# A change to a kernel

A Trainium2 kernel in raw Bass. Each change is traced through the code before it is run; then its result is given, and at the end why.

## The inputs

From the reference program:

~~~python
kernel_name = 'mk_adj_resnorm_d1_adj_r2_fb550d'
_drawn_inputs = setup_inputs
def setup_inputs(seed: int=0):
    np.random.seed(seed)
    _w = jnp.asarray
    def _rec_inputs():
        import jax
        import jax.numpy as jnp
        _gk = jax.random.key(seed)
        x = 7.22e-05 + 1 * jax.random.normal(jax.random.fold_in(_gk, 1), (2048, 512), jnp.float32)
        _w = (1.0 + jnp.arange(2048, dtype=jnp.float32)) ** (-0.5)
        _w = _w / _w.mean()
        _pij = jnp.clip(0.000976562 * _w[:, None] * _w[None, :], 0.0, 1.0)
        _a = jax.random.uniform(jax.random.fold_in(_gk, 2), (2048, 2048)) < _pij
        _a = jnp.logical_or(_a, jnp.swapaxes(_a, -1, -2))
        _a = jnp.logical_or(_a, jnp.eye(2048, dtype=bool))
        _af = _a.astype(jnp.float32)
        _d = jnp.maximum(_af.sum(-1), 1.0) ** (-0.5)
        _af = _af * _d[..., :, None] * _d[..., None, :]
        adj = _af
        return (x, adj)
    x, adj = _rec_inputs()
    def _L0_gnn_setup():
        import jax, jax.numpy as jnp
        import numpy as np
        N = 4096
        D = 512
        def adjacent_mat(adj):
            adj = adj + jnp.eye(adj.shape[0], dtype=adj.dtype)
            deg = jnp.sum(adj, axis=1)
            dinv = jnp.where(deg > 0, deg ** (-0.5), 0.0).astype(adj.dtype)
            return dinv[:, None] * adj * dinv[None, :]
        key = jax.random.key(seed)
        k1, k2 = jax.random.split(key)
        x = jax.random.normal(k1, (N, D), dtype=jnp.float32)
        Coefficient2 = 1e-08 * jnp.ones((N, N), dtype=jnp.float32)
        A = jax.random.uniform(k2, (N, N), dtype=jnp.float32)
        return {'x': x, 'Coefficient2': Coefficient2, 'A': A}
    _L0_gnn_all = _L0_gnn_setup()
    _L0_gnn_in = {k: v for k, v in _L0_gnn_all.items() if k in ()}
    del _L0_gnn_all
    return {'x': x, 'adj': adj}
def setup_inputs(seed=0):
    import zlib
    import numpy as np
    out = dict(_drawn_inputs(seed))
    spreads = {}
    factors = {}
    for name, (base, spread) in spreads.items():
        noise = np.random.default_rng([zlib.crc32(name.encode()), seed]).standard_normal(out[name].shape)
        drawn = base * np.exp(spread * noise) if base else spread * noise
        out[name] = jnp.asarray(drawn.astype(out[name].dtype))
    for name, factor in factors.items():
        out[name] = (out[name] * factor).astype(out[name].dtype)
    return out
~~~

## The kernel

This version passes the check below. Parts that the changes do not touch are left out, as marked.

~~~python
def build(nc, x, adj, out):
    from contextlib import ExitStack
    import concourse.bass as bass
    from concourse import mybir
    F32, F32R = mybir.dt.float32, mybir.dt.float32r
    ALU = mybir.AluOpType
    ACT = mybir.ActivationFunctionType
    AXIS = mybir.AxisListType
    P = 128
    N, D = x.shape
    NB = N // P
    G = 4
    NR = NB - G
    CB = 4
    NC = NB // CB
    S = 32
    NS = P // S
    SLOTS = 6
    KEPT = 4
    HALVED = 5
    FIRST_LOW = [5, 6, 8]
    F = 4
    PANEL = NB * P * F
    LOT = G * P * F
    EPS = 1e-5
    TINY = 1e-30
    REST = [4, 5, 6, 7, 8, 1, 9, 2, 10, 3, 11]
    H = D // 2
    HK = NB // 2
    PAIRS = NB // 2
    KK = [4, 5, 6, 7, 0, 1, 2, 3]
    EARLY_TURNS = {NB - 4: 1, NB - 3: 1, NB - 2: 1}
    ON_FLY = 5
    B11, T1, T2, T3, T4, B21, B22 = range(7)
    TURNED = [m for i in range(PAIRS) for m in (i, i + HK)]
    HALVES = [2, 3, 2, 2, 2, 3, 3, 3, 1]
    LATE = 26
    PRODUCTS = [("a11", B11), ("s1", T1), ("s2", T2), ("s4", B22), ("s3", T3), ("a12", B21), ("a22", T4)]
    RING = 4
# ... lines 40 to 44 left out
    scratch = nc.dram_tensor("turned_rows", [NB, 2, P, CB, 2 * P], F32, kind="Internal").ap()
    scratch_tiles = scratch.rearrange("m e (s b) t g -> m e t b s g", b=S)
    ctx = ExitStack()
    with ctx:
        place = [1152]
        def at(name, shape, dt, offset):
            return nc.alloc_sbuf_tensor_at(name, shape, dt, offset=offset)
        def room(size):
            offset = place[0]
            place[0] += -(-size // 32) * 32
            return offset
        def sb(name, shape, dt):
            size = F
            for n in shape[1:]:
                size *= n
            return at(name, shape, dt, room(size))
        def sem(name):
            return ctx.enter_context(nc.semaphore(name))
# ... lines 63 to 68 left out
        store_lo = at("store_lo", [P, NB, NR - 1, P], F32R, store_at)
# ... lines 70 to 73 left out
        col_acc = sb("col_acc", [P, NB - 1, P], F32)
        c0_at = room(PANEL)
        c0 = at("c0", [P, NB, P], F32, c0_at)
        c0_lo = at("c0_lo", [P, NB, P], F32R, c0_at)
        lots_at = room(KEPT * 2 * LOT)
        lots_s, lots_r = [[at(f"lots_{name}{j}", [P, n, 2, G, P], dt, where) for j, (n, where) in
                           enumerate(((KEPT, lots_at), (SLOTS - KEPT, w_hi_at + PANEL)))]
                          for name, dt in (("s", F32), ("r", F32R))]
        SLOT = HK * P * F
        strips_late = at("strips_late", [P, NS, 2, P], F32, w_hi_at)
        turned_late = at("turned_late", [P, CB, 2, P], F32, w_hi_at + SLOT)
        strips = [at(f"strips{e}", [P, NS, 2, P], F32, early_at + (1 + e) * SLOT) for e in range(2)]
        turned = [at(f"turned{e}", [P, CB, 2, P], F32, early_at + (3, 0)[e] * SLOT) for e in range(2)]
        zs_at = early_at + 4 * SLOT
        z_top = at("z_top", [P, D], F32, zs_at)[:]
        z_bot = at("z_bot", [P, D], F32, zs_at + D * F)[:]
        ze_at = zs_at + 2 * D * F
        w_next = at("w_next", [P, NB, P], F32R, ze_at)
        Z_PLACE = [2, 3, 4, 1, 0]
        z_early, z_early_r = [at(f"z_early{name}", [P, ON_FLY, 3, CB, P], dt, ze_at)
                              for name, dt in (("", F32), ("_r", F32R))]
        assert ze_at + ON_FLY * 3 * CB * P * F <= place[0]
        def z_part(c, b, n, h, rounded=True):
            if c < ON_FLY and b in (B11, B21, B22):
                q = (B11, B21, B22).index(b)
                of = (z_early_r if rounded else z_early)[:, Z_PLACE[c], q:q + n]
                return of.rearrange("p n (h a) c -> p n h a c", h=2)[:, :, h]
            if c < ON_FLY:
                p, q = REST[c], b - T1
            elif b in (T2, T3, T4):
                p, q = KK[c] + HK, b - T2
            else:
                p, q = KK[c], (B11, T1, B21, B22).index(b)
            of = (store_lo if rounded else store)[:, CB * q:CB * q + CB * n, p - 1]
            return of.rearrange("p (n h a) c -> p n h a c", n=n, h=2)[:, :, h]
        def slot_pair(name, where):
            return at(name, [P, HK, P], F32, where)[:], at(f"{name}_r", [P, HK, P], F32R, where)[:]
        u_hi_at = u_lo_at - NB * D * F
        sides = [
            {"a11": early_at + SLOT, "a21": early_at + 2 * SLOT, "a22": early_at, "s1": early_at + 3 * SLOT,
             "a11_lo": u_hi_at, "a12": u_hi_at + SLOT, "s2": u_hi_at + 2 * SLOT, "s4": u_hi_at + 3 * SLOT},
            {"a11": u_hi_at + 4 * SLOT, "a21": u_hi_at + 5 * SLOT, "a22": u_hi_at + 6 * SLOT,
             "s1": u_hi_at + 7 * SLOT, "a11_lo": u_lo_at + 4 * SLOT, "a12": u_lo_at + 5 * SLOT,
             "s2": u_lo_at + 6 * SLOT, "s4": u_lo_at + 7 * SLOT}]
        side_f, side_r = [], []
        for e, of in enumerate(sides):
            pairs = {name: slot_pair(f"{name}_{e}", where) for name, where in of.items()}
            side_f.append({name: pair[0] for name, pair in pairs.items()})
            side_r.append({name: pair[1] for name, pair in pairs.items()})
            side_f[e]["s3"], side_r[e]["s3"] = pairs["a21"]
        ring = [at(f"ring{r}", [P, HK, P], F32R, where)[:] for r, where in
                enumerate((w_hi_at + PANEL, w_hi_at + PANEL + SLOT, u_lo_at, u_lo_at + SLOT))]
        xy = [at(f"xy{e}", [P, 2, D], F32, u_lo_at + (2 + e) * SLOT) for e in range(2)]
# ... lines 127 to 136 left out
        dinv = sb("dinv", [P, NB], F32)
        dinv_half = sb("dinv_half", [P, NB], F32)
        stats = sb("stats", [P, 2, 6], F32)
        mean_var = sb("mean_var", [P, 2, 2], F32)
        minus_mean = sb("minus_mean", [P, 2], F32)
        var_eps = sb("var_eps", [P, 2], F32)
        rstd = sb("rstd", [P, 2], F32)
        ps = ctx.enter_context(nc.psum_tensor("ps", [P, 8, CB * P], F32))
        acc_last = [ps[:, m] for m in range(G)]
        acc_first = ps[:, G]
        idle = ps[:, G + 1, 0:P]
        csum = ps[:, G + 1]
        tp = [ps[:, n].rearrange("p (b c) -> p b c", c=P) for n in (G + 2, G + 3)]
        parked = [ps[:, m].rearrange("p (b c) -> p b c", c=P) for m in range(G)]
        acc_rest = [ps[:, G + 3], csum, ps[:, G + 2]]
        acc_x = [ps[:, 0, 0:H], ps[:, 1, 0:H]]
        acc_y, acc_z = ps[:, 2, 0:H], ps[:, 3, 0:H]
        s_const = sem("constants_made")
        s_ident = sem("ident_made")
        s_in = [sem(f"step_loaded{k}") for k in range(NB)]
        s_half = [sem(f"step_half_loaded{k}") for k in range(1, HALVED)]
        s_tail = [sem(f"row_tail_loaded{k}") for k in range(1, HALVED)]
        s_in0 = [sem(f"step0_part_loaded{h}") for h in range(3)]
        s_tm0 = sem("row0_mirrored_in_psum")
        s_x = [sem(f"x_loaded{k}") for k in range(NB)]
        s_tc = sem("cols_transposed")
        s_add = sem("row_chunk_added")
        s_c0 = sem("col0_chunk_stored")
        s_d0 = sem("col0_diag_added")
        s_diag = sem("store_diag_added")
        s_diagl = sem("lot_diag_added")
        s_tm = sem("row_mirrored_in_psum")
# ... lines 169 to 195 left out
        s_kept = [sem(f"turned_stored{e}") for e in range(2)]
        s_zt = sem("z_top_made")
        s_zb = sem("z_bottom_made")
        s_zd = sem("z_difference_made")
        s_zh = sem("z_hi_ready")
        s_zl = sem("z_lo_ready")
        s_u8 = sem("first_u_tiles_done")
        s_raw = {name: [sem(f"{name}_loaded{e}") for e in range(2)] for name in ("a11", "a12", "a21", "a22")}
        s_sum = sem("sum_made")
        s_s3 = sem("third_sum_made")
        s_hi2 = sem("hi2_ready")
        s_lo2 = sem("lo2_ready")
        s_mm2 = sem("product_done")
        s_x2 = [sem(f"x2_loaded{e}") for e in range(2)]
        s_c = sem("product_added")
        s_stat = sem("stats_made")
        s_var = sem("var_made")
        s_mean = sem("minus_mean_made")
        s_veps = sem("var_eps_made")
        s_rstd = sem("rstd_made")
        s_sub = sem("mean_subtracted")
        s_y = sem("y_normalised")
        s_out = [sem(f"out_stored{e}") for e in range(2)]
        block = ctx.enter_context(nc.Block())
        def slot_of(k):
            return KEPT + k if k < SLOTS - KEPT else k % KEPT
        def lot(k, lots, part):
            j = slot_of(k)
            return lots[0][:, j, part] if j < KEPT else lots[1][:, j - KEPT, part]
        def lot_sum(k):
            return lot(k, lots_s, 0)
        def lot_lo(k):
            return lot(k, lots_r, 0)
        def lot_hi(k):
            return lot(k, lots_r, 1)
        def row(k, b0, b1):
            if b1 == 1:
                return c0[:, 0:1]
            if b0 >= NR:
                return lot_sum(k)[:, b0 - NR:b1 - NR]
            return store[:, k, b0 - 1:b1 - 1]
        def col(k, b0, b1):
            if k == NB - 2:
                return col_slots[2][:, NB - 5:NB - 4]
            return c0[:, b0:b1] if k == 0 else col_slots[(k - 1) % 3][:, b0 - k - 1:b1 - k - 1]
        def chunks_of(k):
            if k == 0:
                return [(0, 1), (1, 5), (5, 9), (9, NR), (NR, NB)]
            return [(b, min(b + CB, NR)) for b in range(k, NR, CB)] + [(max(k, NR), NB)]
        def chunk_at(k):
            return sum(len(chunks_of(j)) for j in range(k))
        def mirrors_of(k):
            parts = [(i, max(b0, k + 1), b1) for i, (b0, b1) in enumerate(chunks_of(k)) if b1 > k + 1]
            return parts[-1:] + parts[:-1]
        def mirror_at(k):
            return sum(len(mirrors_of(j)) for j in range(1, min(k, NR)))
        MIRRORS = mirror_at(NR)
        FIRST = chunks_of(0)[1:]
        FIRST = [(0, FIRST[0][1])] + FIRST[1:]
        def first_group(k):
            return next(n for n, (b0, b1) in enumerate(FIRST) if b0 <= k < b1)
        def near_chunk(k):
            return chunk_at(k) + next(i for i, (b0, b1) in enumerate(chunks_of(k)) if b0 <= k + 1 < b1) + 1
        def last_part(k):
            return (max(k + 2, NR), NB) if k + 2 < NB else None
        def main_part(k):
            return (k + 2, NR) if k + 2 < NR else None
        def last_parts(k):
            return sum(last_part(j) is not None for j in range(k))
        def main_parts(k):
            return sum(main_part(j) is not None for j in range(k))
        def done_by(k):
            if k < 1 or k >= NR:
                return (G + 1) * max(k, 0)
            return (G + 1) * k - (2 if k < 3 else 3 if k < 8 else G + 1)
        def bank_of(k, i):
            return i % 2 if k < 2 else 0
        def hi_of(n):
            return w_next if n == 1 else w_hi[:, (n + 1) % 2 if n == 0 else n % 2]
        def parts_after(n):
            if n < ON_FLY:
                return n, True, True
            c = ON_FLY + (n - ON_FLY) // 2
            return c, (n - ON_FLY) % 2 == 0, (n - ON_FLY) % 2 == 1
        def source_of(m):
            if m >= NR:
                return acc_last[m - NR]
            return acc_first if m == 0 else acc_rest[REST.index(m) % 3]
        def strips_of(h):
            return strips[h % 2] if h < LATE else strips_late
        def turned_of(h):
            return turned[h % 2] if h < LATE else turned_late
        SUMS = ["s1", "s2", "s4"]
        def low_of(j):
            i, (name, _) = j // 7, PRODUCTS[j % 7]
            return side_r[i % 2]["a11_lo" if name == "a11" else name]
        def raw_of(j):
            i, (name, _) = j // 7, PRODUCTS[j % 7]
            return side_f[i % 2][name]
        LAST = 7 * PAIRS
        @block.sync
        def _(sp):
            def load_first():
                for h, (b0, b1) in enumerate(((1, 5), (5, NR), (NR, NB))):
                    sp.dma_start(c0[:, b0:b1], a_cols[0, :, b0:b1]).then_inc(s_in0[h], 16)
                    if h == 0:
                        sp.dma_start(c0[:, 0:1], a_rows[0, :, 0:1]).then_inc(s_in0[h], 16)
                    sp.dma_start(row(0, b0, b1), a_rows[0, :, b0:b1]).then_inc(s_in0[h], 16)
                sp.dma_start(u_x[:, 0], x_rows[0]).then_inc(s_x[0], 16)
            def load_step(k):
                early = s_half[k - 1] if k < HALVED else s_in[k]
                if k < HALVED:
                    sp.dma_start(row(k, k, k + CB), a_rows[k, :, k:k + CB]).then_inc(early, 16)
                elif k < NR:
                    sp.dma_start(store[:, k, k - 1:NR - 1], a_rows[k, :, k:NR]).then_inc(early, 16)
                if k < NB - 1:
# ... lines 312 to 315 left out
                    if k < HALVED:
                        sp.dma_start(row(k, k + CB, NR), a_rows[k, :, k + CB:NR]).then_inc(s_tail[k - 1], 16)
                    if b < NB:
                        sp.dma_start(col(k, b, NB), a_cols[k, :, b:NB]).then_inc(s_in[k], 16)
# ... lines 320 to 324 left out
            def load_strips(h):
                m, e = TURNED[h // 2], h % 2
                for s in (0, 2, 1, 3):
                    sp.dma_start(strips_of(h)[S * s:S * s + S].rearrange("p u g c -> p u (g c)"),
                                 a_strips[m, e, s]).then_inc(s_strip[e], 16)
            def keep_turned(h):
                m, e = TURNED[h // 2], h % 2
                sp.wait_ge(s_turn, 2 * h + 2)
                sp.dma_start(scratch[m, e], turned_of(h).rearrange("p t g c -> p t (g c)")).then_inc(s_kept[e], 16)
            def load_side(i, name):
                e, (row2, half) = i % 2, (int(name[1]) - 1, int(name[2]) - 1)
                done = {"a11": 1, "a12": 6, "a21": 5, "a22": 7}[name]
                if i >= 2:
                    sp.wait_ge(s_mm2, 7 * (i - 2) + done)
                    if name == "a11":
                        sp.wait_ge(s_s3, i - 1)
                for t in range(CB):
                    sp.dma_start(side_f[e][name][S * t:S * t + S].rearrange("p (s g) c -> p s (g c)", s=NS),
                                 scratch_tiles[i + HK * row2, half, t]).then_inc(s_raw[name][e], 16)
            def load_x(i):
                e = i % 2
                if i >= 2:
                    sp.wait_ge(s_out[e], 32 * (i // 2))
                for r in range(2):
                    sp.dma_start(xy[e][:, r], x_rows[i + HK * r]).then_inc(s_x2[e], 16)
            def store_out(i, r):
                sp.wait_ge(s_y, 2 * i + r + 1)
                sp.dma_start(out_rows[i + HK * r], xy[i % 2][:, r]).then_inc(s_out[i % 2], 16)
            load_first()
            for k in range(1, NB):
# ... lines 355 to 398 left out
        def _(pool):
# ... lines 400 to 408 left out
            def accumulate(k, b0, b1, signal):
                nc.gpsimd.tensor_tensor(col_acc[:, b0 - 1:b1 - 1], col_acc[:, b0 - 1:b1 - 1], row(k, b0, b1),
                                        ALU.add).then_inc(signal, 1)
            def invert_root(k):
                pool.wait_ge(s_safe, k + 1)
                nc.gpsimd.tensor_tensor(deg_pow[:, k:k + 1], deg_safe[:, k:k + 1], mhalf[:],
                                        ALU.pow).then_inc(s_pow, 1)
                pool.wait_ge(s_pow, k + 1)
                pool.wait_ge(s_pos, k + 1)
                nc.gpsimd.tensor_tensor(dinv[:, k:k + 1], deg_pow[:, k:k + 1], deg_pos[:, k:k + 1],
                                        ALU.mult).then_inc(s_dinv, 1)
            for k in range(NB):
                invert_root(k)
                if k >= 1 and main_part(k):
                    pool.wait_ge(s_ul, k + 1)
                    pool.wait_ge(s_wlo, k + 1)
                    accumulate(k, *main_part(k), s_cb)
                if k + 1 < NB - 1:
                    pool.wait_ge(s_add, near_chunk(k + 1))
                    pool.wait_ge(s_ca, last_parts(k + 1))
                    pool.wait_ge(s_cb, main_parts(k + 1))
                    pool.wait_ge(s_near, k + 1)
                    accumulate(k + 1, k + 2, k + 3, s_near)
                if 1 <= k < NR:
                    diag = store[:, k, k - 1]
                    nc.gpsimd.tensor_tensor(diag, diag, ident2[:], ALU.add).then_inc(s_diag, 1)
            def z_difference(c, out_, a, b, op):
                nc.gpsimd.tensor_tensor(z_part(c, out_, 1, 1, False)[:, 0], a, b, op).then_inc(s_zd, 1)
            def half_of(z, h):
                return z[:, h * H:h * H + H].rearrange("p (a c) -> p a c", c=P)
            def rest_low(n):
                tiles = slice(NB - CB, NB)
                pool.wait_ge(s_hi, NC * n + NC)
                nc.gpsimd.tensor_tensor(store_lo[:, tiles, REST[n] - 1], store[:, tiles, REST[n] - 1],
                                        hi_of(n)[:, tiles], ALU.subtract).then_inc(s_lop, 1)
            def third_sum(i):
                f = side_f[i % 2]
                pool.wait_ge(s_sum, 3 * i + 2)
                nc.gpsimd.tensor_tensor(f["s3"], f["a11"], f["a21"], ALU.subtract).then_inc(s_s3, 1)
            pool.wait_ge(s_cb, main_parts(NB))
            pool.wait_ge(s_near, NB - 1)
            rest_low(1)
            rest_low(2)
            for n in range(len(REST)):
# ... lines 453 to 455 left out
                if top:
                    pool.wait_ge(s_zt, c + 1)
                    z_difference(c, T1, half_of(z_top, 1), half_of(z_top, 0), ALU.subtract)
                if bottom:
                    pool.wait_ge(s_zb, c + 1)
                    z_difference(c, T3, half_of(z_bot, 1), half_of(z_top, 1), ALU.subtract)
                    pool.wait_ge(s_zd, 4 * c + 2)
                    z_difference(c, T2, z_part(c, T3, 1, 1, False)[:, 0], half_of(z_top, 0), ALU.add)
                    pool.wait_ge(s_zd, 4 * c + 3)
                    z_difference(c, T4, half_of(z_bot, 0), z_part(c, T2, 1, 1, False)[:, 0], ALU.subtract)
                if n == 0:
                    rest_low(3)
                elif 2 <= n < len(REST) - 2:
                    rest_low(n + 2)
            def rstd_of(q):
                j = q % 2
                if q < 2 * PAIRS - 2:
                    pool.wait_ge(s_var, q + 1)
                    nc.gpsimd.tensor_scalar(minus_mean[:, j:j + 1], mean_var[:, j, 0:1], -1.0, None,
                                            ALU.mult).then_inc(s_mean, 1)
                    nc.gpsimd.tensor_scalar(var_eps[:, j:j + 1], mean_var[:, j, 1:2], EPS, None,
                                            ALU.add).then_inc(s_veps, 1)
                pool.wait_ge(s_veps, q + 1)
                nc.gpsimd.tensor_tensor(rstd[:, j:j + 1], var_eps[:, j:j + 1], mhalf[:], ALU.pow).then_inc(s_rstd, 1)
            for i in range(PAIRS):
                if i + 1 < PAIRS:
                    third_sum(i + 1)
                for r in range(2):
                    rstd_of(2 * i + r)
        @block.tensor
        def _(pe):
            def passes(out_, hi, lo, mov_hi, mov_lo, first, last, onto=False):
                nc.tensor.matmul(out_, hi, mov_hi, start=first, stop=False, skip_group_check=onto)
                nc.tensor.matmul(out_, hi, mov_lo, start=False, stop=False, skip_group_check=onto)
                return nc.tensor.matmul(out_, lo, mov_hi, start=False, stop=last, skip_group_check=onto)
            def keep_busy(n):
                for _ in range(n):
                    nc.tensor.transpose(idle, ident[:], ident[:])
            def first_step():
                for i, (b0, b1) in enumerate(chunks_of(0)):
                    if i == 2:
                        keep_busy(19)
                    if i in (0, 2, 4):
                        pe.wait_ge(s_in0[i // 2], 48 if i == 0 else 32)
                    if i >= 2:
                        pe.wait_ge(s_add, i - 1)
                    for b in range(b0, b1):
                        last = nc.tensor.transpose(tp[i % 2][:, b - b0], c0[:, b], ident[:])
                    last.then_inc(s_tc, 1)
                    if i >= 2:
                        mirror_first(i - 1)
                mirror_first(NC)
            def mirror_first(i):
                b0, b1 = chunks_of(0)[i]
                pe.wait_ge(s_add, i + 1)
                for b in range(b0, b1):
                    last = nc.tensor.transpose(parked[i - 1][:, b - b0], row(0, b, b + 1)[:, 0], ident[:])
                last.then_inc(s_tm0, 1)
            def transpose_cols(k, i, b0, b1):
                pe.wait_ge(s_add, chunk_at(k) + i - (k == 1 and i > 0))
                if k > NR + 1:
                    pe.wait_ge(s_mlo, k - 1 - NR)
                for b in range(b0, b1):
                    src = row(k, b, b + 1) if b == k else col(k, b, b + 1)
                    last = nc.tensor.transpose(tp[bank_of(k, i)][:, b - b0], src[:, 0], ident[:])
                last.then_inc(s_tc, 1)
            def mirror(k, n, i, b0, b1):
                pe.wait_ge(s_add, chunk_at(k) + i + 1)
                if n:
                    pe.wait_ge(s_mir, n)
                for b in range(b0, b1):
                    last = nc.tensor.transpose(tp[1][:, b - b0], row(k, b, b + 1)[:, 0], ident[:])
                last.then_inc(s_tm, 1)
            def mirror_corner(k):
                pe.wait_ge(s_diagl, k - NR + 1)
                pe.wait_ge(s_add, chunk_at(k + 2))
                for b in range(k + 1, NB):
                    last = nc.tensor.transpose(tp[0][:, b - k - 1], row(k, b, b + 1)[:, 0], ident[:])
                last.then_inc(s_tm, 1)
            def col_sums(k):
                pe.wait_ge(s_near, k)
                pe.wait_ge(s_deg, k)
                nc.tensor.matmul(csum[:, k:k + 1], col_acc[:, k - 1], ones[:], start=True, stop=True).then_inc(s_ones, 1)
            def multiply_unit(k, m):
                if m == 0:
# ... lines 541 to 554 left out
            def multiply_rest(n, tiles):
                p = REST[n]
                for t in tiles:
                    if n == 0 and t == 0:
                        pe.wait_ge(s_mir, MIRRORS)
                    if t % CB == 0:
                        if n >= 1 and t == NB - CB:
                            pe.wait_ge(s_lop, n)
                        else:
                            pe.wait_ge(s_lo, NC * n + t // CB + 1 - max(n - 1, 0))
                    last = passes(acc_rest[n % 3], hi_of(n)[:, t], store_lo[:, t, p - 1], u_hi[:, t], u_lo[:, t],
                                  t == 0, t == NB - 1)
                    if n == len(REST) - 1 and t == HK - 1:
                        last.then_inc(s_u8, 1)
                if t == NB - 1:
                    last.then_inc(s_mm, 1)
            pe.wait_ge(s_ident, 2)
            keep_busy(20)
# ... lines 573 to 613 left out
                    pe.wait_ge(s_mlo, G - 1)
                elif n > 2:
                    c, top, _ = parts_after(n - 3)
                    if REST[n - 3] < HK:
                        pe.wait_ge(s_zt, c + 1)
                    else:
                        pe.wait_ge(s_zb, c + 1)
                multiply_rest(n, range(NB))
            def multiply2(i, s):
                j, (_, b) = 7 * i + s, PRODUCTS[s]
                acc = (acc_x[i % 2], acc_z, acc_x[i % 2], acc_z, acc_x[i % 2], acc_y, acc_x[i % 2])[s]
                seen = (7 * (i - 1), 7 * (i - 1) + 4, 7 * i + 1, 7 * i + 2, 7 * i + 3, 7 * (i - 1) + 6, 7 * i + 5)[s]
                pe.wait_ge(s_lo2, j + 1)
                if seen > 0:
                    pe.wait_ge(s_c, seen)
                hi, lo = ring[j % RING], low_of(j)
                for c in range(HK):
                    if i == 0 and c == HK - 1:
                        pe.wait_ge(s_zl, 4 * c + (1 if b == B11 else 2 if b == T1 else 3 if b in (B21, B22) else 4))
                    last = passes(acc, hi[:, KK[c]], lo[:, KK[c]], z_part(c, b, 1, 0)[:, 0], z_part(c, b, 1, 1)[:, 0],
                                  s in (0, 1, 5) and c == 0, c == HK - 1, s in (2, 3, 4, 6))
                last.then_inc(s_mm2, 1)
            pe.wait_ge(s_zl, 4 * HK - 4)
            for i in range(PAIRS):
                for s in range(7):
                    multiply2(i, s)
        @block.scalar
        def _(act):
            def lot_high(k):
                if k < NR:
                    act.wait_ge(s_add, chunk_at(k + 1))
                else:
                    act.wait_ge(s_diagl, k - NR + 1)
                b = max(k, NR) - NR
                nc.scalar.activation(lot_hi(k)[:, b:G], lot_sum(k)[:, b:G], ACT.Copy).then_inc(s_whi, 1)
            def store_mirrors(k, n0, n1):
                for n, (i, b0, b1) in list(enumerate(mirrors_of(k)))[n0:n1]:
                    act.wait_ge(s_tm, mirror_at(k) + n + 1)
                    nc.scalar.activation(store[:, b0:b1, k - 1], tp[1][:, 0:b1 - b0], ACT.Copy).then_inc(s_mir, 1)
            def corner_high(k):
                act.wait_ge(s_tm, MIRRORS + k - NR + 1)
                act.wait_ge(s_prod, NB - KEPT)
                j = slot_of(k + 1)
                nc.scalar.activation(lots_r[0][:, j:j + NB - 1 - k, 1, k - NR], tp[0][:, 0:NB - 1 - k],
                                     ACT.Copy).then_inc(s_mhi, 1)
            def store_first(n):
                act.wait_ge(s_tm0, n + 1)
                b0, b1 = chunks_of(0)[n + 1]
                nc.scalar.activation(c0[:, b0:b1], parked[n][:, 0:b1 - b0], ACT.Copy).then_inc(s_c0, 1)
            def first_sum(b0, b1, signal):
                nc.scalar.activation(col_acc[:, b0 - 1:b1 - 1], row(0, b0, b1), ACT.Copy).then_inc(signal, 1)
            def first_high(n):
                act.wait_ge(s_c0, n + 1)
                if n == 0:
                    act.wait_ge(s_d0, 1)
                b0, b1 = FIRST[n]
                nc.scalar.activation(w_hi[:, 0, b0:b1], c0[:, b0:b1], ACT.Copy).then_inc(s_p0hi, 1)
            def u_high(k):
                act.wait_ge(s_x[k], 16)
                act.wait_ge(s_dinv, k + 1)
                nc.scalar.activation(u_hi[:, k], u_x[:, k], ACT.Copy, scale=dinv[:, k:k + 1]).then_inc(s_uh, 1)
            def rest_high(n, cs=range(NC)):
                if n == 0:
# ... lines 677 to 682 left out
                else:
                    act.wait_ge(s_mm, n - 1 if n > 3 else 1)
                act.wait_ge(s_mir, mirror_at(REST[0] + 1) if n == 0 else MIRRORS)
                act.wait_ge(s_diag, REST[0] if n == 0 else NR - 1)
                for c in cs:
                    nc.scalar.activation(hi_of(n)[:, CB * c:CB * c + CB], store[:, CB * c:CB * c + CB, REST[n] - 1],
                                         ACT.Copy).then_inc(s_hi, 1)
            def z_made(c, m, z, signal):
                if c > 0:
                    act.wait_ge(s_zd, 4 * c)
                    act.wait_ge(s_zl, 4 * c - 1)
                nc.scalar.activation(z, source_of(m), ACT.Copy, scale=dinv_half[:, m:m + 1]).then_inc(signal, 1)
            def z_high(c, b, n, src):
                nc.scalar.activation(z_part(c, b, n, 0), src, ACT.Copy).then_inc(s_zh, 1)
            def blocks(z, n):
                return z[:, 0:n * H].rearrange("p (n a c) -> p n a c", n=n, c=P)
# ... lines 699 to 715 left out
            def side_high(j):
                i, name = j // 7, PRODUCTS[j % 7][0]
                if j >= RING:
                    act.wait_ge(s_mm2, j - RING + 1)
                elif j < 2:
                    act.wait_ge(s_mm, len(REST) - 1)
                else:
                    act.wait_ge(s_u8, 1)
                if name in SUMS:
                    act.wait_ge(s_sum, 3 * i + SUMS.index(name) + 1)
                elif name == "s3":
                    act.wait_ge(s_s3, i + 1)
                else:
                    act.wait_ge(s_raw[name][i % 2], 64 * (i // 2 + 1))
                nc.scalar.activation(ring[j % RING], raw_of(j), ACT.Copy).then_inc(s_hi2, 1)
            def normalise(q):
                j, y = q % 2, xy[q // 2 % 2][:, q % 2]
                act.wait_ge(s_mean, q + 1)
                nc.scalar.activation(y, y, ACT.Identity, bias=minus_mean[:, j:j + 1]).then_inc(s_sub, 1)
                act.wait_ge(s_sub, q + 1)
                act.wait_ge(s_rstd, q + 1)
                nc.scalar.activation(y, y, ACT.Copy, scale=rstd[:, j:j + 1]).then_inc(s_y, 1)
            for k in range(NB):
                if 1 <= k - 1 < NR:
                    store_mirrors(k - 1, 0, 1)
                if 2 <= k <= NR:
                    u_high(k - 1)
                if 1 <= k - 1 < NR:
                    store_mirrors(k - 1, 1, NC)
                if k > NR:
                    corner_high(k - 1)
# ... lines 747 to 767 left out
            z_after(1)
            for n in range(2, len(REST) - 2):
                rest_high(n + 2)
                z_after(n)
            z_after(len(REST) - 2)
            side_high(0)
            side_high(1)
            side_high(2)
            act.wait_ge(s_mm, len(REST))
            z_made(HK - 1, NB - 1 - G, z_bot, s_zb)
            act.wait_ge(s_zb, HK)
            z_high(HK - 1, B21, 2, blocks(z_bot, 2))
            side_high(3)
            act.wait_ge(s_zd, 4 * HK)
            z_high(HK - 1, T2, 3, z_part(HK - 1, T2, 3, 1, False))
            for j in range(RING, LAST):
                side_high(j)
                if j % 7 == 3 and j > 7:
                    normalise(2 * (j // 7) - 2)
                if j % 7 == 4 and j > 7:
                    normalise(2 * (j // 7) - 1)
        @block.vector
        def _(dve):
            def add_chunk(k, i, b0, b1):
                dve.wait_ge(s_tc, chunk_at(k) + i + 1)
                if 1 <= k < HALVED and i == 1:
                    dve.wait_ge(s_tail[k - 1], 16)
                w = row(k, b0, b1)
                bank = tp[bank_of(k, i)]
                nc.vector.scalar_tensor_tensor(w, bank[:, 0:b1 - b0], 1.0, w, ALU.mult, ALU.add,
                                               accum_out=part_sum[:, k, i:i + 1]).then_inc(s_add, 1)
            def degrees(k):
                n = len(chunks_of(k))
                dve.wait_ge(s_add, chunk_at(k + 1))
                if n > 1:
                    nc.vector.tensor_reduce(row_sum[:, k:k + 1], part_sum[:, k, 0:n], AXIS.X, ALU.add).then_inc(s_rsum, 1)
                else:
                    nc.vector.tensor_scalar(row_sum[:, k:k + 1], part_sum[:, k, 0:1], 1.0, None, ALU.mult).then_inc(s_rsum, 1)
                dve.wait_ge(s_rsum, k + 1)
                if k == 0:
                    nc.vector.tensor_scalar(deg[:, 0:1], row_sum[:, 0:1], 0.5, None, ALU.mult).then_inc(s_deg, 1)
                else:
                    dve.wait_ge(s_ones, k)
# ... lines 811 to 813 left out
                nc.vector.tensor_scalar(deg_safe[:, k:k + 1], deg[:, k:k + 1], 1.0, TINY, ALU.add,
                                        ALU.max).then_inc(s_safe, 1)
                nc.vector.tensor_scalar(deg_pos[:, k:k + 1], deg[:, k:k + 1], -1.0, None, ALU.is_gt).then_inc(s_pos, 1)
            def sum_lot(k):
                b0, b1 = last_part(k)
                nc.vector.tensor_tensor(col_acc[:, b0 - 1:b1 - 1], col_acc[:, b0 - 1:b1 - 1], row(k, b0, b1),
                                        ALU.add).then_inc(s_ca, 1)
            def first_low(n):
                dve.wait_ge(s_p0hi, n + 1)
                b0, b1 = FIRST[n]
                nc.vector.tensor_tensor(c0_lo[:, b0:b1], c0[:, b0:b1], w_hi[:, 0, b0:b1], ALU.subtract).then_inc(s_p0lo, 1)
            def lot_low(k):
                dve.wait_ge(s_whi, k + 1)
                dve.wait_ge(s_ca, last_parts(k + 1))
                if k + 1 >= NR:
                    dve.wait_ge(s_near, min(k + 1, NB - 1))
                if k == 0:
                    dve.wait_ge(s_tm0, NC)
# ... lines 832 to 838 left out
            def corner_low(k):
                dve.wait_ge(s_mhi, k - NR + 1)
                j = slot_of(k + 1)
                slots = slice(j, j + NB - 1 - k)
                nc.vector.tensor_tensor(lots_r[0][:, slots, 0, k - NR], tp[0][:, 0:NB - 1 - k],
                                        lots_r[0][:, slots, 1, k - NR], ALU.subtract).then_inc(s_mlo, 1)
            def u_low(k):
                dve.wait_ge(s_uh, k + 1)
                nc.vector.scalar_tensor_tensor(u_lo[:, k], u_x[:, k], dinv[:, k:k + 1], u_hi[:, k],
                                               ALU.mult, ALU.subtract).then_inc(s_ul, 1)
            def rest_low(n, cs=range(NC - 1)):
                dve.wait_ge(s_cb, main_parts(REST[0] if n == 0 else NB))
                dve.wait_ge(s_near, REST[0] if n == 0 else NB - 1)
                for c in cs:
                    dve.wait_ge(s_hi, NC * n + c + 1)
                    tiles = slice(CB * c, CB * c + CB)
                    nc.vector.tensor_tensor(store_lo[:, tiles, REST[n] - 1], store[:, tiles, REST[n] - 1],
                                            hi_of(n)[:, tiles], ALU.subtract).then_inc(s_lo, 1)
            def z_low(c, b, n, src):
                nc.vector.tensor_tensor(z_part(c, b, n, 1), src, z_part(c, b, n, 0), ALU.subtract).then_inc(s_zl, 1)
            def blocks(z, n):
                return z[:, 0:n * H].rearrange("p (n a c) -> p n a c", n=n, c=P)
            def z_after(n):
                c, top, bottom = parts_after(n)
                if top:
                    dve.wait_ge(s_zh, 4 * c + 1)
                    z_low(c, B11, 1, blocks(z_top, 1))
                    dve.wait_ge(s_zh, 4 * c + 2)
                    z_low(c, T1, 1, z_part(c, T1, 1, 1, False))
                if bottom:
                    dve.wait_ge(s_zh, 4 * c + 3)
                    z_low(c, B21, 2, blocks(z_bot, 2))
                    dve.wait_ge(s_zh, 4 * c + 4)
                    z_low(c, T2, 3, z_part(c, T2, 3, 1, False))
            def turn(h):
                e = h % 2
                dve.wait_ge(s_strip[e], 64 * (h // 2 + 1))
                if h > LATE:
                    dve.wait_ge(s_kept[1 - e], 16 * ((h - 1) // 2 + 1))
                elif h >= 2:
                    dve.wait_ge(s_kept[e], 16 * (h // 2))
                for g in range(2):
                    nc.vector.transpose(turned_of(h)[:, :, g].rearrange("p t (q u) -> p u t q", u=NS),
                                        strips_of(h)[:, :, g].rearrange("p u (t b) -> p u t b", b=S)).then_inc(s_turn, 1)
            turns = list(range(2 * NB))
            def turn_some(n):
                for _ in range(n):
                    turn(turns.pop(0))
            dve.wait_ge(s_ident, 2)
            for k in range(NB):
# ... lines 889 to 911 left out
                if k >= NR:
                    diag = lot_sum(k)[:, k - NR]
                    nc.vector.tensor_tensor(diag, diag, ident2[:], ALU.add).then_inc(s_diagl, 1)
                if k > NR:
                    corner_low(k - 1)
# ... lines 917 to 927 left out
            lot_low(NB - 1)
            nc.vector.tensor_scalar(dinv_half[:], dinv[:], 0.5, None, ALU.mult).then_inc(s_dhalf, 1)
            rest_low(1)
            turn_some(2)
# ... lines 932 to 941 left out
            def side_sum(i, n):
                f, e, name = side_f[i % 2], i % 2, SUMS[n]
                loaded = 64 * (i // 2 + 1)
                if name == "s1":
                    dve.wait_ge(s_raw["a21"][e], loaded)
                    dve.wait_ge(s_raw["a22"][e], loaded)
                    if i >= 2:
                        dve.wait_ge(s_mm2, 7 * (i - 2) + 2)
                    a, b, op = f["a21"], f["a22"], ALU.add
                elif name == "s2":
                    dve.wait_ge(s_raw["a11"][e], loaded)
                    if i >= 2:
                        dve.wait_ge(s_mm2, 7 * (i - 2) + 3)
                    a, b, op = f["s1"], f["a11"], ALU.subtract
                else:
                    dve.wait_ge(s_raw["a12"][e], loaded)
                    if i >= 2:
                        dve.wait_ge(s_mm2, 7 * (i - 2) + 4)
                    a, b, op = f["a12"], f["s2"], ALU.subtract
                if n > 0:
                    dve.wait_ge(s_sum, 3 * i + n)
                nc.vector.tensor_tensor(f[name], a, b, op).then_inc(s_sum, 1)
            def side_low(j):
                if j < LAST:
                    dve.wait_ge(s_hi2, j + 1)
                    if j % 7 == 0 and j >= 14:
                        dve.wait_ge(s_mm2, j - 13)
                    nc.vector.tensor_tensor(low_of(j), raw_of(j), ring[j % RING], ALU.subtract).then_inc(s_lo2, 1)
            def add_product(i, s):
                e, j = i % 2, 7 * i + s
                r, h = ((0, 0), (1, 1), (0, 1), (0, 1), (1, 1), (0, 0), (1, 0))[s]
                acc = (acc_x[e], acc_z, acc_x[e], acc_z, acc_x[e], acc_y, acc_x[e])[s]
                if s == 0:
                    dve.wait_ge(s_x2[e], 32 * (i // 2 + 1))
                before = {3: 3, 4: 2, 5: 1}.get(s)
                if before:
                    dve.wait_ge(s_c, 7 * i + before)
                dve.wait_ge(s_mm2, j + 1)
                y = xy[e][:, r, h * H:h * H + H]
                nc.vector.tensor_tensor(y, acc, y, ALU.add).then_inc(s_c, 1)
            def statistics(q):
                i, r = q // 2, q % 2
                dve.wait_ge(s_c, 7 * i + (6 if r == 0 else 7))
                nc.vector.bn_stats(stats[:, r], xy[i % 2][:, r]).then_inc(s_stat, 1)
                if q >= 2:
                    dve.wait_ge(s_rstd, q - 1)
                    dve.wait_ge(s_mean, q - 1)
                dve.wait_ge(s_stat, q + 1)
                nc.vector.bn_aggr(mean_var[:, r], stats[:, r]).then_inc(s_var, 1)
            def normalise(q):
                i, r = q // 2, q % 2
                y = xy[i % 2][:, r]
                dve.wait_ge(s_var, q + 1)
                if q >= 2:
                    dve.wait_ge(s_y, q - 1)
                nc.vector.tensor_scalar(var_eps[:, r:r + 1], mean_var[:, r, 1:2], EPS, None, ALU.add).then_inc(s_veps, 1)
                dve.wait_ge(s_rstd, q + 1)
                nc.vector.tensor_scalar(y, y, mean_var[:, r, 0:1], rstd[:, r:r + 1], ALU.subtract, ALU.mult).then_inc(s_y, 1)
            z_after(len(REST) - 2)
            side_sum(0, 0)
# ... lines 1002 to 1006 left out
            side_low(2)
            dve.wait_ge(s_zh, 4 * HK - 1)
            z_low(HK - 1, B21, 2, blocks(z_bot, 2))
            side_low(3)
            dve.wait_ge(s_zh, 4 * HK)
            z_low(HK - 1, T2, 3, z_part(HK - 1, T2, 3, 1, False))
            for i in range(PAIRS):
# ... lines 1014 to 1024 left out
def kernel(x, adj):
    import numpy as np
    import concourse.bacc as bacc
    from concourse import mybir
    from concourse.bass_utils import run_bass_kernel_spmd
    nc = bacc.Bacc("TRN2", target_bir_lowering=False, num_devices=1, dynamic_dma_scratch_size=1024)
    arrays = {"x": np.ascontiguousarray(x), "adj": np.ascontiguousarray(adj)}
    aps = [nc.dram_tensor(n, a.shape, mybir.dt.float32, kind="ExternalInput").ap() for n, a in arrays.items()]
    out = nc.dram_tensor("out", arrays["x"].shape, mybir.dt.float32, kind="ExternalOutput").ap()
    build(nc, *aps, out)
    return run_bass_kernel_spmd(nc, [arrays], core_ids=[0]).results[0]["out"]
~~~

## The check

Each version is built for the chip and then run in the instruction-level simulator with its race detector on. The run must end, and the outputs must be finite and agree with the reference within bounds. A version can fail by a data race, a semaphore race, a deadlock, NaN or inf, wrong values, a read of memory that it has not written, or a refusal by the build. The simulator fills memory that was never written with NaN and refuses most reads of bytes that still belong to an earlier tile.

## Change 1, to the kernel above

~~~diff
--- before.py
+++ after.py
@@ -86,6 +86,7 @@
         turned = [at(f"turned{e}", [P, CB, 2, P], F32, early_at + (3, 0)[e] * SLOT) for e in range(2)]
         zs_at = early_at + 4 * SLOT
         z_top = at("z_top", [P, D], F32, zs_at)[:]
+        cross = at("cross", [P, 4, H], F32, zs_at)
         z_bot = at("z_bot", [P, D], F32, zs_at + D * F)[:]
         ze_at = zs_at + 2 * D * F
         w_next = at("w_next", [P, NB, P], F32R, ze_at)
@@ -106,6 +107,16 @@
                 p, q = KK[c], (B11, T1, B21, B22).index(b)
             of = (store_lo if rounded else store)[:, CB * q:CB * q + CB * n, p - 1]
             return of.rearrange("p (n h a) c -> p n h a c", n=n, h=2)[:, :, h]
+        def z_both(c, b):
+            if c < ON_FLY and b in (B11, B21, B22):
+                return z_early_r[:, Z_PLACE[c], (B11, B21, B22).index(b)]
+            if c < ON_FLY:
+                p, q = REST[c], b - T1
+            elif b in (T2, T3, T4):
+                p, q = KK[c] + HK, b - T2
+            else:
+                p, q = KK[c], (B11, T1, B21, B22).index(b)
+            return store_lo[:, CB * q:CB * q + CB, p - 1]
         def slot_pair(name, where):
             return at(name, [P, HK, P], F32, where)[:], at(f"{name}_r", [P, HK, P], F32R, where)[:]
         u_hi_at = u_lo_at - NB * D * F
@@ -149,8 +160,8 @@
         tp = [ps[:, n].rearrange("p (b c) -> p b c", c=P) for n in (G + 2, G + 3)]
         parked = [ps[:, m].rearrange("p (b c) -> p b c", c=P) for m in range(G)]
         acc_rest = [ps[:, G + 3], csum, ps[:, G + 2]]
-        acc_x = [ps[:, 0, 0:H], ps[:, 1, 0:H]]
-        acc_y, acc_z = ps[:, 2, 0:H], ps[:, 3, 0:H]
+        acc_x = [ps[:, 0], ps[:, 1]]
+        acc_y, acc_z = ps[:, 2], ps[:, 3]
         s_const = sem("constants_made")
         s_ident = sem("ident_made")
         s_in = [sem(f"step_loaded{k}") for k in range(NB)]
@@ -208,6 +219,8 @@
         s_mm2 = sem("product_done")
         s_x2 = [sem(f"x2_loaded{e}") for e in range(2)]
         s_c = sem("product_added")
+        s_cp = sem("cross_part_copied")
+        s_cx = sem("cross_part_added")
         s_stat = sem("stats_made")
         s_var = sem("var_made")
         s_mean = sem("minus_mean_made")
@@ -293,6 +306,7 @@
             i, (name, _) = j // 7, PRODUCTS[j % 7]
             return side_f[i % 2][name]
         LAST = 7 * PAIRS
+        PLACES = ((0, 0), (1, 1), (0, 1), (0, 1), (1, 1), (0, 0), (1, 0))
         @block.sync
         def _(sp):
             def load_first():
@@ -477,11 +491,28 @@
                                             ALU.add).then_inc(s_veps, 1)
                 pool.wait_ge(s_veps, q + 1)
                 nc.gpsimd.tensor_tensor(rstd[:, j:j + 1], var_eps[:, j:j + 1], mhalf[:], ALU.pow).then_inc(s_rstd, 1)
+            def add_cross(i, s):
+                e, j = i % 2, 7 * i + s
+                r, h = PLACES[s]
+                pool.wait_ge(s_cp, j + 1)
+                if j < LAST - 1:
+                    pool.wait_ge(s_c, j + 1)
+                else:
+                    pool.wait_ge(s_x2[e], 32 * (i // 2 + 1))
+                y = xy[e][:, r, h * H:h * H + H]
+                nc.gpsimd.tensor_tensor(y, cross[:, j % 4], y, ALU.add).then_inc(s_cx, 1)
             for i in range(PAIRS):
+                add_cross(i, 0)
+                if i > 0:
+                    rstd_of(2 * i - 1)
+                for s in range(1, 3):
+                    add_cross(i, s)
                 if i + 1 < PAIRS:
                     third_sum(i + 1)
-                for r in range(2):
-                    rstd_of(2 * i + r)
+                for s in range(3, 7):
+                    add_cross(i, s)
+                rstd_of(2 * i)
+            rstd_of(2 * PAIRS - 1)
         @block.tensor
         def _(pe):
             def passes(out_, hi, lo, mov_hi, mov_lo, first, last, onto=False):
@@ -626,12 +657,24 @@
                 pe.wait_ge(s_lo2, j + 1)
                 if seen > 0:
                     pe.wait_ge(s_c, seen)
+                    pe.wait_ge(s_cp, seen)
                 hi, lo = ring[j % RING], low_of(j)
+                onto = s in (2, 3, 4, 6)
                 for c in range(HK):
                     if i == 0 and c == HK - 1:
                         pe.wait_ge(s_zl, 4 * c + (1 if b == B11 else 2 if b == T1 else 3 if b in (B21, B22) else 4))
-                    last = passes(acc, hi[:, KK[c]], lo[:, KK[c]], z_part(c, b, 1, 0)[:, 0], z_part(c, b, 1, 1)[:, 0],
-                                  s in (0, 1, 5) and c == 0, c == HK - 1, s in (2, 3, 4, 6))
+                    if j == LAST - 1:
+                        last = passes(acc[:, 0:H], hi[:, KK[c]], lo[:, KK[c]], z_part(c, b, 1, 0)[:, 0],
+                                      z_part(c, b, 1, 1)[:, 0], False, c == HK - 1, True)
+                        continue
+                    if c > 0:
+                        nc.tensor.matmul(acc[:, 0:H], lo[:, KK[c]], z_part(c, b, 1, 0)[:, 0], start=False, stop=False,
+                                         skip_group_check=True)
+                    last = nc.tensor.matmul(acc, hi[:, KK[c]], z_both(c, b), start=not onto and c == 0,
+                                            stop=c == HK - 1, skip_group_check=onto)
+                    if c == 0:
+                        nc.tensor.matmul(acc[:, 0:H], lo[:, KK[c]], z_part(c, b, 1, 0)[:, 0], start=False, stop=False,
+                                         skip_group_check=True)
                 last.then_inc(s_mm2, 1)
             pe.wait_ge(s_zl, 4 * HK - 4)
             for i in range(PAIRS):
@@ -728,6 +771,15 @@
                 else:
                     act.wait_ge(s_raw[name][i % 2], 64 * (i // 2 + 1))
                 nc.scalar.activation(ring[j % RING], raw_of(j), ACT.Copy).then_inc(s_hi2, 1)
+            def keep_cross(i, s):
+                j = 7 * i + s
+                if j >= 4:
+                    act.wait_ge(s_cx, j - 3)
+                elif j == 0:
+                    act.wait_ge(s_zl, 4 * HK)
+                act.wait_ge(s_mm2, min(j + 1, LAST - 1))
+                acc = (acc_x[i % 2], acc_z, acc_x[i % 2], acc_z, acc_x[i % 2], acc_y, acc_x[i % 2])[s]
+                nc.scalar.activation(cross[:, j % 4], acc[:, H:D], ACT.Copy).then_inc(s_cp, 1)
             def normalise(q):
                 j, y = q % 2, xy[q // 2 % 2][:, q % 2]
                 act.wait_ge(s_mean, q + 1)
@@ -780,7 +832,10 @@
             side_high(3)
             act.wait_ge(s_zd, 4 * HK)
             z_high(HK - 1, T2, 3, z_part(HK - 1, T2, 3, 1, False))
-            for j in range(RING, LAST):
+            for j in range(RING, LAST + RING):
+                keep_cross((j - RING) // 7, (j - RING) % 7)
+                if j >= LAST:
+                    continue
                 side_high(j)
                 if j % 7 == 3 and j > 7:
                     normalise(2 * (j // 7) - 2)
@@ -969,19 +1024,22 @@
                     nc.vector.tensor_tensor(low_of(j), raw_of(j), ring[j % RING], ALU.subtract).then_inc(s_lo2, 1)
             def add_product(i, s):
                 e, j = i % 2, 7 * i + s
-                r, h = ((0, 0), (1, 1), (0, 1), (0, 1), (1, 1), (0, 0), (1, 0))[s]
+                r, h = PLACES[s]
                 acc = (acc_x[e], acc_z, acc_x[e], acc_z, acc_x[e], acc_y, acc_x[e])[s]
                 if s == 0:
                     dve.wait_ge(s_x2[e], 32 * (i // 2 + 1))
                 before = {3: 3, 4: 2, 5: 1}.get(s)
                 if before:
-                    dve.wait_ge(s_c, 7 * i + before)
+                    dve.wait_ge(s_cx, 7 * i + before)
+                if j == LAST - 1:
+                    dve.wait_ge(s_cx, LAST - 1)
                 dve.wait_ge(s_mm2, j + 1)
                 y = xy[e][:, r, h * H:h * H + H]
-                nc.vector.tensor_tensor(y, acc, y, ALU.add).then_inc(s_c, 1)
+                nc.vector.tensor_tensor(y, acc[:, 0:H], y, ALU.add).then_inc(s_c, 1)
             def statistics(q):
                 i, r = q // 2, q % 2
                 dve.wait_ge(s_c, 7 * i + (6 if r == 0 else 7))
+                dve.wait_ge(s_cx, 7 * i + (7 if r == 1 or i == PAIRS - 1 else 6))
                 nc.vector.bn_stats(stats[:, r], xy[i % 2][:, r]).then_inc(s_stat, 1)
                 if q >= 2:
                     dve.wait_ge(s_rstd, q - 1)
~~~

### Trace

1. The diff, hunk by hunk.
 - `cross`: SBUF [P, 4, H] F32 at `zs_at`, aliasing z_top and z_bot.
 - `z_both(c, b)`: a [P, 4, P] F32R view of hi and lo together.
 - `acc_x`, `acc_y`, `acc_z`: whole banks 0 to 3 in place of half banks.
 - `s_cp`, `s_cx` and `PLACES`: two new semaphores and the target table.
 - Pool: `add_cross` on xy, with rstd_of and third_sum moved.
 - Tensor: one 512-wide product for hi, a 256-wide one for lo, and the old form for j = 55.
 - Scalar: `keep_cross` copies acc[:, H:D] to cross; the loop grows by RING.
 - Vector: `add_product` reads acc[:, 0:H]; its waits and those of `statistics` change.

2. Space and aliasing. D = 512, so z_top and z_bot are 2048 bytes each at `zs_at`. `cross` is 4·256·4 = 4096 bytes, exactly both. Could an old reader be live at the first write? `keep_cross` at j = 0 waits `s_zl` 32, and z_low gives 4 increments for each of 8 values of c. The last z_low follows the ACT copy that waited `s_zd` 32, so ACT, DVE and Pool reads of z_top and z_bot are all over. That line closes it.

3. `z_both` operands. For c < 5 and B11, B21 or B22 the view is `z_early_r[:, place, q]`, [P, 4, P]. `z_part` splits those four tiles as (h a), with h = 0 hi and h = 1 lo. The stream is therefore 256 hi columns, then 256 lo columns. The output has 512 fp32, one bank, as the Trainium skill's PSUM page allows. The store_lo branches use the same p and q as `z_part`. Layout and legality hold.

4. Accumulation. For s = 0, 1, 5, c = 0 issues the hi product with start over the full bank, then lo onto columns 0:H without start. Later c issue lo first, then hi, and the last instruction is hi, which carries `s_mm2`. Matmuls complete in program order, so the increment covers all. For s = 2, 3, 4, 6 nothing starts, and both halves add onto the earlier sums. Can PE overwrite an unread half? It waits `s_c` and `s_cp` for `seen`: s = 2 of i = 3 waits 22, product 21 read by both. Sound for j up to 54.

5. Cross slots. `keep_cross` at j = 4 writes slot 0 and waits `s_cx` 1, which add_cross(0,0) gives. At j = 30 (slot 2) it waits 27, which covers j = 26, the same slot. At j = 55 it waits 52, covering j = 51, slot 3. Reuse is ordered.

6. Does Pool's new order deadlock? ACT at loop j = 11 runs keep_cross for 7 and waits `s_cx` 4, which needs add_cross(0,3) after third_sum(1), which needs `s_sum` 5. ACT's side_high(10), name s4 with i = 1, already waited `s_sum` 6, so that holds. Normalise of q = 2i−2 at j = 7i+3 needs rstd_of(2i−2), behind add_cross(i−1,6), whose `s_cp` 7i is given by keep_cross at the start of that same trip. Normalise of 2i−1 at 7i+4 needs add_cross(i,0), with `s_cp` 7i+1 from that trip and `s_c` 7i+1 from DVE. DVE's place for statistics and side_low is in left-out lines. No printed cycle appears.

7. xy updates before the last product. Place (0,1) has s = 2 and 3; DVE at s = 3 waits `s_cx` 7i+3, so Pool's s = 2 is over. s = 4 shares (1,1) with s = 1 and waits 7i+2; s = 5 shares (0,0) with s = 0 and waits 7i+1. Pool waits `s_c` j+1 each time. `statistics` for r = 0 waits `s_cx` 7i+6 (7i+7 at i = PAIRS−1), for r = 1 7i+7. All ordered.

8. The last product, j = 55, on xy. Pool takes the else branch: it waits `s_cp` 56 and `s_x2[1]` 128, not `s_c`. It reads and writes `xy[1][:, 1, 0:H]`. DVE's `add_product(7, 6)` reads and writes the same slice. Its wait is `dve.wait_ge(s_cx, LAST - 1)`, which is 55. Increment 55 comes from add_cross for j = 54; the one for j = 55 is increment 56. Does another wait order them? `dve.wait_ge(s_mm2, 56)` concerns PE alone. `statistics(14)` waits `s_cx` 56 because i = PAIRS−1; if DVE issues it before add_product(7,6), that orders the pair. Its place is in the left-out DVE loop, so this is open: a lost update and race if it comes later, covered if earlier.

9. The last product, j = 55, in PSUM. Product (7,6) uses acc_x[1], bank 1. ACT's `keep_cross(7, 6)` waits `s_mm2` min(56, 55) = 55 and reads `acc[:, H:D]` of bank 1, holding the cross sum of s = 0, 2, 4. The data is right, since PE's last form writes only 0:H. What orders the two? PE waits `s_lo2` 56, `s_c` 54 and `s_cp` 54. The copy of j = 55 gives `s_cp` 56, which PE never waits for, and ACT does not wait for `s_mm2` 56.

10. Timing of step 9. At `s_mm2` 55, PE may start 24 matmuls of 256 columns into bank 1, over all 128 partitions. ACT meanwhile copies j = 54 from bank 2, then j = 55 from bank 1. The windows plainly overlap. The PSUM page says a TensorE write and a ScalarE read in one bank and quadrant collide even on disjoint columns, and that readers get wrong data. So this is a bank conflict, although no byte is shared.

11. Remaining places. Could the whole-bank use of 0 to 3 hit an old reader at i = 0? PE waits `s_zl` 28 before the loop, so z_made for c up to 6 is done; c = 7 reads REST index 9, which is bank 7, and index 10, which is bank 5. `s_veps` increments by DVE for q = 14 come after Pool's q = 13, since by then Pool has passed add_cross(7,3). Both close.

12. Weighing. Earlier products, slots and semaphores are ordered. In the tail, ACT reads bank 1 while PE writes bank 1 with no semaphore between, whatever the left-out lines hold. A second unordered pair on `xy[1][:, 1, 0:H]` depends on where statistics(14) stands. Both are data races. A pass would need the bank conflict not to be reported for disjoint columns and statistics(14) to come first. The forecast is a data race at the last product.

Verdict before the run: it fails with a data race (chance of passing: 27 in 100).

### Result

The version failed with a data race.

~~~text
PsumBankConflict: PSUM bank conflict (core 0): Activation READ(ps) and the earlier DVE READ(ps) both use PSUM bank 0, partitions 0-31, and nothing orders them: the earlier instruction is DVE instruction #289 and engine Activation is only synchronized with DVE instructions through #288.
Prior Instruction I-5099 : DVE TensorTensor wait:S[product_done]>=1 out=[dt.float32@xy0_113_set:[[1024, 128], [1, 256]]] in=[dt.float32@ps_set:[[4096, 128], [1, 256]], dt.float32@xy0_113_set:[[1024, 128], [1, 256]]] op=AluOpType.add  update:S[product_added]++1
Current Instruction I-4060 : ACT Activation wait:S[product_done]>=1 out=[dt.float32@cross_72_set:[[1024, 128], [1, 256]]] in=[dt.float32@ps_set+256:[[4096, 128], [1, 256]], 0, 1, 0] func=ActivationFunctionType.Copy  update:S[cross_part_copied]++1
~~~

## Trying a fix

The message pairs two readers of bank 0: DVE's `add_product(0, 0)`, instruction #289, takes columns 0 to 255, and ACT's `keep_cross(0, 0)` columns 256 to 511. Both wait for `s_mm2` 1, and neither for the other. ACT knows DVE through #288, likely the last `z_low` behind `s_zl` 32. The added `nc.scalar.activation(cross[:, j % 4], ...)` set it off, for every product. A repair must order each pair or remove it. ACT waiting for `s_c` fits: #289 ran before ACT reached `side_high(4)`, so that add cannot sit behind `side_low(4)`. The last copy instead belongs before the last product, because step 9's pair on bank 1 needs PE to wait for `s_cp` 56. Step 8's pair on `xy` needs `s_cx` 56 in place of 55.

~~~diff
--- before.py
+++ after.py
@@ -658,5 +658,5 @@
                 if seen > 0:
                     pe.wait_ge(s_c, seen)
-                    pe.wait_ge(s_cp, seen)
+                    pe.wait_ge(s_cp, LAST if j == LAST - 1 else seen)
                 hi, lo = ring[j % RING], low_of(j)
                 onto = s in (2, 3, 4, 6)
@@ -779,4 +779,5 @@
                     act.wait_ge(s_zl, 4 * HK)
                 act.wait_ge(s_mm2, min(j + 1, LAST - 1))
+                act.wait_ge(s_c, min(j + 1, LAST - 1))
                 acc = (acc_x[i % 2], acc_z, acc_x[i % 2], acc_z, acc_x[i % 2], acc_y, acc_x[i % 2])[s]
                 nc.scalar.activation(cross[:, j % 4], acc[:, H:D], ACT.Copy).then_inc(s_cp, 1)
@@ -1033,5 +1034,5 @@
                     dve.wait_ge(s_cx, 7 * i + before)
                 if j == LAST - 1:
-                    dve.wait_ge(s_cx, LAST - 1)
+                    dve.wait_ge(s_cx, LAST)
                 dve.wait_ge(s_mm2, j + 1)
                 y = xy[e][:, r, h * H:h * H + H]
~~~

Each copy before j = 55 now follows DVE's read of its bank. At j = 55 the copy waits for `s_c` 55, PE then waits for `s_cp` 56, and DVE adds after `s_cx` 56, so the chain runs ACT, PE and Pool, DVE without a cycle. The new risk is a deadlock if a left-out DVE trip puts `side_low(j + 4)` before `add_product(j)`; the message speaks against that for j = 0. A hidden second fault in the later products weighs more. Chance of passing: 77 in 100.

The patched version passed the check.

The pass confirms the three edits together; none was run alone, nor on a chip. The patch cures the reported pair and keeps the wide products. "for every product" was not shown: the run reported j = 0 alone, and the left-out DVE loop could order other pairs. At j = 55 the waits on `s_mm2` differ, 55 for ACT and 56 for DVE, but that alone does not order the two reads. "needs `s_cx` 56" says too much, since `statistics(14)` may already order that pair. So does "needs PE to wait for `s_cp` 56": ACT waiting for `s_mm2` 56 would order that pair too. The forecast guessed at left-out lines, and said so.

## Why change 1 failed

Two engines may not access one bank and quadrant at once, and two reads are no exception. A shared wait on the producer releases both readers and orders neither. Before the change DVE alone read the products out of PSUM, and PE's wait for `s_c` kept the next product off them. The Trainium skill's PSUM page gives the rule: a ScalarE read against a VectorE read raised `PSUM_COLLISION` on 20 of 20 executes, disjoint columns included, and colliding readers mostly get wrong data. A chip is exposed to harm whenever the two reads overlap.

The trace in hindsight. The reported pair was missed: steps 9 and 10 reached the outcome through another bank conflict, ACT's copy for j = 55 against PE in bank 1. By the printed waits that one is real, unless the left-out DVE loop puts `side_low(55)`, which gives PE its `s_lo2` 56, behind `statistics(14)`; step 12's "whatever the left-out lines hold" therefore claims too much. It comes later, and no run reported it. Step 4 noted "product 21 read by both" and never tested the two readers against each other. Step 12 is false in "Earlier products, slots and semaphores are ordered": at j = 0 ACT and DVE both start at `s_mm2` 1 in bank 0. The result shows that disjoint columns do not excuse a bank. Step 8 rested on the left-out DVE loop and stays open, so step 12's "Both are data races" claims more than step 8 had shown. The patched version orders both tail pairs by printed waits, `s_cp` 56 for PE and `s_cx` 56 for DVE.

To carry over. When a change adds a second engine that evacuates part of a PSUM bank, check the two readers against each other as well as against TensorE: waits on the same matmul semaphore do not order them, and disjoint columns of one bank still conflict within the same 32-partition quadrant.
